# A change to a kernel

A Trainium2 kernel in Tile. Each change is traced through the code before it is run; then its result is given, and at the end why.

## The inputs

The reference program's inputs, by name, type and shape:

~~~text
x: float32 [4, 1024, 512]
ctx_1024: float32 [4, 1024, 512]
L0_xattn_Wq: float32 [512, 512]
L0_xattn_Wk: float32 [512, 512]
L0_xattn_Wv: float32 [512, 512]
L0_xattn_bv: float32 [512]
L0_xattn_Wo: float32 [512, 512]
L0_xattn_bo: float32 [512]
L0_ffn_controller: float32 [512, 32, 4]
L0_ffn_f1: float32 [512, 32, 4, 32]
L0_ffn_bias: float32 [32, 4, 32]
L0_ffn_f2: float32 [32, 4, 32, 512]
~~~

## The kernel

This version passes the check below.

~~~python
import math
from collections import deque
from contextlib import ExitStack
import concourse.bass as bass
import concourse.tile as tile
from concourse import mybir
from concourse.bass import ds, ts
from concourse.masks import make_identity
from concourse._compat import with_exitstack
F32 = mybir.dt.float32
BF16 = mybir.dt.bfloat16
AF = mybir.ActivationFunctionType
ALU = mybir.AluOpType
AX = mybir.AxisListType
PSUM = bass.MemoryType.PSUM
P = 128
EPS = 1e-5
NEG = -3.0e38
def layernorm_stats(nc, pool, x, n, eps_exp):
    stats = pool.tile([P, n, 6], F32, tag="ln_stats", name="ln_stats")
    mv = pool.tile([P, n, 2], F32, tag="ln_mv", name="ln_mv")
    rstd = pool.tile([P, n], F32, tag="ln_rstd", name="ln_rstd")
    for i in range(n):
        nc.vector.bn_stats(stats[:, i, :], x[:, i, :])
        nc.vector.bn_aggr(mv[:, i, :], stats[:, i, :])
    nc.vector.tensor_scalar_add(rstd, mv[:, :, 1], EPS)
    nc.gpsimd.tensor_tensor(rstd, rstd, eps_exp[:, :n], ALU.pow)
    return mv, rstd
@with_exitstack
def attention_phase(
    ctx: ExitStack, tc, consts, x, xT, ctxT, wqT, wkT, wvT, bv, woT, bo, ctrl, tie,
    x2_dram, stats_dram, inverse_dram, routed,
):
    nc = tc.nc
    ident, ident16, mhalf = consts
    B, D, S = ctxT.shape
    HD = 32
    NC = D // P
    NT = S // P
    R = P // HD
    HS = 512
    scale = 1.0 / math.sqrt(HD)
    NU = B * NC
    LARGE, SMALL, TURN = 0.86, 0.11, 0.2
    now, dve, act, bank = [0.0], [0.0], [0.0], [0.0]
    read = deque([0.0] * 3)
    def given(engine, cost):
        engine[0] = max(engine[0], now[0] + 0.2) + cost
        return engine[0]
    def scores_free():
        return max(read[0], read[1]) + 0.1
    def scores_given(work, engine, cost):
        now[0] = max(now[0], scores_free()) + work
        for _ in range(2):
            read.popleft()
            read.append(given(engine, cost))
    compute = {
        mybir.EngineType.PE, mybir.EngineType.DVE, mybir.EngineType.Activation, mybir.EngineType.Pool
    }
    ordered = ExitStack()
    ordered.enter_context(tc.manual_schedule(engines=compute | {mybir.EngineType.SP}))
    opool = ctx.enter_context(tc.tile_pool(name="attn_out", bufs=1))
    units = ExitStack()
    wpool = units.enter_context(tc.tile_pool(name="attn_w", bufs=1))
    cpool = units.enter_context(tc.tile_pool(name="attn_ctx", bufs=3))
    kvpool = units.enter_context(tc.tile_pool(name="attn_kv", bufs=3))
    qpool = units.enter_context(tc.tile_pool(name="attn_q", bufs=2))
    ppool = units.enter_context(tc.tile_pool(name="attn_p", bufs=6))
    apool = units.enter_context(tc.tile_pool(name="attn_acc", bufs=4))
    spool = units.enter_context(tc.tile_pool(name="attn_small", bufs=2))
    ps_s = units.enter_context(tc.tile_pool(name="ps_s", bufs=3, space=PSUM))
    ps_av = units.enter_context(tc.tile_pool(name="ps_av", bufs=1, space=PSUM))
    ps_m = units.enter_context(tc.tile_pool(name="ps_m", bufs=1, space=PSUM))
    weights = {}
    def load_weight(key, src):
        w = (opool if key == "o" else wpool).tile([P, NC, D], F32, tag=f"w_{key}", name=f"w_{key}")
        nc.sync.dma_start(w, src.rearrange("(c p) n -> p c n", p=P))
        weights[key] = w
    cts, xnTs = {}, {}
    def load_ctx(b, half):
        ct = cpool.tile([P, NC, HS], F32, tag="ct", name=f"ct_{b}_{half}")
        nc.sync.dma_start(ct, ctxT[b, :, ts(half, HS)].rearrange("(c p) t -> p c t", p=P))
        cts[b, half] = ct
    def load_step(b, half):
        load_ctx(b, half)
        return
        yield
    aside, pieces_left = deque(), {}
    def later(name, cost, work, front=False):
        pieces_left[name] = (cost, work)
        if front:
            aside.appendleft(name)
        else:
            aside.append(name)
    def finish(*names):
        for name in names:
            if name in pieces_left:
                cost, work = pieces_left.pop(name)
                work()
                given(dve, cost)
    def beside(budget):
        while aside and budget > 0:
            name = aside.popleft()
            if name in pieces_left:
                budget -= pieces_left[name][0]
                finish(name)
    x_t = x.rearrange("b (h t p) d -> b h p t d", p=P, t=4)
    def ln_steps(b):
        held, ready, stats = {}, {}, {}
        def load(half):
            if half == 0:
                xnTs[b] = qpool.tile([P, NC, S], F32, tag="xnT", name=f"xnT_{b}", bufs=1)
            xt = qpool.tile([P, 4, D], F32, tag="xt", name=f"xt_{b}_{half}", bufs=1)
            nc.sync.dma_start(xt, x_t[b, half])
            held[half] = xt
        def measure(half, i):
            if i == 0:
                stats[half] = (
                    spool.tile([P, 6], F32, tag="ln_stats", name=f"ln_stats_{b}_{half}"),
                    spool.tile([P, 4, 2], F32, tag="ln_mv", name=f"ln_mv_{b}_{half}"),
                    spool.tile([P, 4], F32, tag="ln_rstd", name=f"ln_rstd_{b}_{half}"),
                )
            st, mv, rstd = stats[half]
            nc.vector.bn_stats(st, held[half][:, i, :])
            nc.vector.bn_aggr(mv[:, i, :], st)
            if i == 3:
                nc.vector.tensor_scalar_add(rstd, mv[:, :, 1], EPS)
                nc.gpsimd.tensor_tensor(rstd, rstd, mhalf, ALU.pow)
        def center(t):
            half, i = divmod(t, 4)
            st, mv, rstd = stats[half]
            xn = ppool.tile([P, 2, HS], F32, tag="pr", name=f"xn_{b}_{t}")[:, 0]
            nc.vector.tensor_scalar(
                xn, held[half][:, i, :], mv[:, i, 0:1], rstd[:, i : i + 1],
                ALU.subtract, ALU.mult,
            )
            ready[t] = xn
        def prepare(half):
            for i in range(4):
                later(("m", b, half, i), 1.0, lambda i=i: measure(half, i))
            later(("pow", b, half), 1.0, lambda: None)
            later(("c", b, half), 0.6, lambda: center(4 * half))
        def step(t):
            half = t // 4
            finish(*(("m", b, half, i) for i in range(4)), ("c", b, half))
            if t % 4 < 3:
                center(t + 1)
                given(dve, 0.6)
            xn = ready.pop(t)
            px = single([P, NC, P], f"px_{b}_{t}")
            for c in range(NC):
                nc.tensor.transpose(px[:, c, :], xn[:, ts(c, P)], ident)
            yield 4 * SMALL, act, 0.6
            nc.scalar.copy(xnTs[b][:, :, ts(t, P)], px)
        return load, prepare, step
    def ln_rows(b):
        stats = {}
        def load(half):
            xt = qpool.tile([P, 4, D], F32, tag="xt", name=f"xt_{b}_{half}", bufs=1)
            nc.sync.dma_start(xt, x_t[b, half])
            mv = spool.tile([P, 2, 4], F32, tag="ln_both", name=f"ln_both_{b}_{half}")
            stats[half] = (xt, mv)
        def measure(half, i):
            xt, mv = stats[half]
            st = spool.tile([P, 6], F32, tag="ln_stats", name=f"ln_stats_{b}_{half}_{i}")
            nc.vector.bn_stats(st, xt[:, i, :])
            nc.vector.bn_aggr(mv[:, :, i], st)
            if i == 3:
                nc.vector.tensor_scalar_add(mv[:, 1], mv[:, 1], EPS)
                nc.gpsimd.tensor_tensor(mv[:, 1], mv[:, 1], mhalf, ALU.pow)
                nc.sync.dma_start(
                    stats_dram[2 * b + half].rearrange("s (i p) -> p s i", p=P), mv
                )
                if half == 0:
                    load(1)
        load(0)
        for half in range(2):
            for i in range(4):
                later(("m", b, half, i), 1.0, lambda half=half, i=i: measure(half, i))
    def ln_turned(b):
        both = {}
        xnTs[b] = qpool.tile([P, NC, S], F32, tag="xnT", name=f"xnT_{b}", bufs=1)
        nc.sync.dma_start(xnTs[b], xT[b].rearrange("(c p) t -> p c t", p=P))
        def spread_stats(half):
            both[half] = qpool.tile([P, 2, HS], F32, tag="both", name=f"both_{b}_{half}", bufs=1)
            nc.sync.dma_start(both[half], stats_dram[2 * b + half].partition_broadcast(P))
        def normalize_chunk(half, c):
            xn = xnTs[b][:, c, ts(half, HS)]
            nc.vector.tensor_tensor(xn, xn, both[half][:, 0], ALU.subtract)
            nc.vector.tensor_tensor(xn, xn, both[half][:, 1], ALU.mult)
            if half == 0 and c == NC - 1:
                spread_stats(1)
        finish(*(("m", b, half, i) for half in range(2) for i in range(4)))
        spread_stats(0)
        for half in range(2):
            later(("wait", b, half), 0.9, lambda: None)
            for c in range(NC):
                later(("n", b, half, c), 1.3, lambda half=half, c=c: normalize_chunk(half, c))
    def ln_step_turned(b):
        ln_turned(b)
        return
        yield
    ks, vs, qs = {}, {}, {}
    first = [True]
    def single(shape, name):
        if first[0]:
            return ps_s.tile(shape, F32, tag="sc", name=name)
        return ps_m.tile(shape, F32, tag="pm", name=name)
    def kq_steps(u):
        b, hc = divmod(u, NC)
        def k_step(half):
            if half == 0:
                ks[u] = kvpool.tile([P, S], F32, tag="kT", name=f"kT_{u}")
            pk = single([P, HS], f"pk_{u}_{half}")
            for c in range(NC):
                nc.tensor.matmul(
                    pk, lhsT=weights["k"][:, c, ts(hc, P)], rhs=cts[b, half][:, c, :],
                    start=(c == 0), stop=(c == NC - 1),
                )
                yield (LARGE,) if c < NC - 1 else (LARGE, act, 0.6)
            nc.scalar.copy(ks[u][:, ts(half, HS)], pk)
        def q_step(half):
            if b:
                finish(*(("n", b, h, c) for h in range(half + 1) for c in range(NC)))
            if half == 0:
                qs[u] = kvpool.tile([P, S], F32, tag="qT", name=f"qT_{u}")
            pq = single([P, HS], f"pq_{u}_{half}")
            for c in range(NC):
                nc.tensor.matmul(
                    pq, lhsT=weights["q"][:, c, ts(hc, P)], rhs=xnTs[b][:, c, ts(half, HS)],
                    start=(c == 0), stop=(c == NC - 1),
                )
                yield (LARGE,) if c < NC - 1 else (LARGE, act, 0.6)
            nc.scalar.activation(qs[u][:, ts(half, HS)], pq, AF.Copy, scale=scale)
        return [q_step(0), q_step(1)], [k_step(0), k_step(1)]
    def v_steps(u):
        b, hc = divmod(u, NC)
        def v_step(half):
            if half == 0:
                vs[u] = kvpool.tile([P, NT, P], F32, tag="v", name=f"v_{u}", bufs=2)
            pv = single([P, 4, P], f"pv_{u}_{half}")
            for t in range(4):
                for c in range(NC):
                    nc.tensor.matmul(
                        pv[:, t, :], lhsT=cts[b, half][:, c, ts(t, P)],
                        rhs=weights["v"][:, c, ts(hc, P)],
                        start=(c == 0), stop=(c == NC - 1),
                    )
                yield (LARGE,) if t < 3 else (LARGE, dve, 0.7)
            nc.vector.tensor_tensor(
                vs[u][:, ts(half, 4), :], pv,
                bv_sb[:, ts(hc, P)].unsqueeze(1).to_broadcast([P, 4, P]), ALU.add,
            )
        return [v_step(0), v_step(1)]
    atTs = {}
    residuals = {}
    def load_residual(b, t):
        finish(("row", b, t - 3), ("row", b - 1, t + 5))
        xt = opool.tile([P, D], F32, tag="xr", name=f"xr_{b}_{t}", bufs=3)
        nc.sync.dma_start(xt, x[b, ts(t, P), :])
        nc.gpsimd.tensor_tensor(xt, xt, bo_sb, ALU.add)
        residuals[b, t] = xt
    moments = opool.tile([P, B * NT, 2], F32, tag="moments", name="moments")
    def measure_row(b, t, x2):
        st = opool.tile([P, 6], F32, tag="row_stats", name=f"row_stats_{b}_{t}", bufs=2)
        nc.vector.bn_stats(st, x2)
        nc.vector.bn_aggr(moments[:, b * NT + t, :], st)
    def o_step(b, t, ahead=None):
        if (b, t) not in residuals:
            load_residual(b, t)
        if ahead:
            load_residual(*ahead)
        finish(*(("at", b * NC + c, t // 4) for c in range(NC)))
        po = ps_m.tile([P, D], F32, tag="pm", name=f"po_{b}_{t}")
        for c in range(NC):
            nc.tensor.matmul(
                po, lhsT=atTs[b * NC + c][:, ts(t, P)], rhs=weights["o"][:, c, :],
                start=(c == 0), stop=(c == NC - 1),
            )
            yield (LARGE,) if c < NC - 1 else (LARGE, dve, 0.7)
        xt = residuals.pop((b, t))
        nc.vector.tensor_tensor(xt, po, xt, ALU.add)
        nc.sync.dma_start(x2_dram[ds(b * S + t * P, P), :], xt)
        later(("row", b, t), 0.9, lambda: measure_row(b, t, xt), front=True)
    masks = []
    for name, base in (("first", 0), ("strict", -1)):
        m = wpool.tile([P, P], BF16, tag=f"mask_{name}", name=f"mask_{name}")
        nc.gpsimd.memset(m, 0.0)
        nc.gpsimd.affine_select(
            out=m, in_=m, compare_op=ALU.is_ge, fill=NEG, base=base,
            pattern=[[-(P + 2), P]], channel_multiplier=P + 1,
        )
        masks.append(m)
    ones16 = wpool.tile([P, P], BF16, tag="ones16", name="ones16")
    nc.gpsimd.memset(ones16, 1.0)
    pick = wpool.tile([P, 4, HD], F32, tag="pick", name="pick")
    nc.gpsimd.memset(pick, 0.0)
    for g in range(4):
        for m in range(g, HD, 4):
            nc.gpsimd.memset(pick[:, g, m : m + 1], 1.0)
    mxs_tiles = []
    for n in range(2):
        m = wpool.tile([P, 4, R, HD], BF16, tag=f"mxs{n}", name=f"mxs{n}")
        nc.vector.memset(m, 0.0)
        mxs_tiles.append(m)
    nms, mxTs = {}, {}
    pieces = [(i, c0, min(HS, (i + 1) * P - c0)) for i in range(NT) for c0 in range(0, (i + 1) * P, HS)]
    def score_piece(u, k):
        i, c0, n = pieces[k]
        kT, qT = ks[u], qs[u]
        half = i // 4
        if (u, half) not in nms:
            nms[u, half] = spool.tile([P, 2, 4, R], F32, tag=f"nm{half}", name=f"nm_{u}_{half}")
        nm = nms[u, half]
        scs = [
            ps_s.tile([P, 2, HS], F32, tag="sc", name=f"sc_{u}_{k}_{g}") for g in range(2)
        ]
        diag = c0 + n == (i + 1) * P
        for r in range(R):
            rr = ds(r * HD, HD)
            nc.tensor.matmul(
                scs[r // 2][:, r % 2, :n], lhsT=qT[rr, ts(i, P)], rhs=kT[rr, ds(c0, n)],
                start=True, stop=not diag,
            )
        if diag:
            for r in range(R):
                nc.tensor.matmul(
                    scs[r // 2][:, r % 2, ds(n - P, P)], lhsT=ident16,
                    rhs=masks[0 if i == 0 else 1], start=False, stop=True,
                )
        scores_given(LARGE * n / HS + (0.45 if diag else 0.1), dve, 0.15 + 2.1e-3 * n)
        for g in range(2):
            nc.vector.tensor_reduce(
                nm[:, c0 // HS, i % 4, ts(g, 2)], scs[g][:, :, :n], AX.X, ALU.max, negate=True
            )
    def split_maxima(u, half):
        nm = nms.pop((u, half))
        mxs = mxs_tiles[half]
        n = nm[:, 0]
        rest = spool.tile([P, 4, R], F32, tag="rest", name=f"rest_{u}_{half}")
        def first_two():
            if half == 1:
                nc.vector.tensor_tensor(n, n, nm[:, 1], ALU.min)
            nc.vector.tensor_copy(mxs[:, :, :, 0], n)
            nc.vector.tensor_tensor(rest, n, mxs[:, :, :, 0], ALU.subtract)
            nc.vector.tensor_copy(mxs[:, :, :, 1], rest)
        def third():
            nc.vector.tensor_tensor(rest, rest, mxs[:, :, :, 1], ALU.subtract)
            nc.vector.tensor_copy(mxs[:, :, :, 2], rest)
            soon.append((now[0] + 1.5, turn()))
        def turn():
            pt = ps_m.tile([P, 4, P], BF16, tag="pm", name=f"pmx_{u}_{half}")
            for i in range(4):
                nc.tensor.transpose(pt[:, i, :], mxs[:, i].rearrange("p r m -> p (r m)"), ident16)
            yield 0.3, dve, 0.4
            mxT = spool.tile(
                [P, HS], BF16, tag=f"mxT{half}", name=f"mxT_{u}_{half}", bufs=1 + half
            )
            nc.vector.tensor_copy(mxT, pt.rearrange("p i q -> p (i q)"))
            mxTs[u, half] = mxT
        later(("split", u, half, 1), 0.7, third, front=True)
        later(("split", u, half, 0), 0.9, first_two, front=True)
    blocks = [(h, j) for h in range(2) for j in range(4 * (h + 1))]
    prs, accs, avs = {}, {}, {}
    def first_query(h, j):
        return max(0, j - 4 * h) * P
    def key_block(u, k):
        h, j = blocks[k]
        kT, qT, mxT = ks[u], qs[u], mxTs[u, h]
        q0 = first_query(h, j)
        n = HS - q0
        scs = [
            ps_s.tile([P, 2, HS], F32, tag="sc", name=f"st_{u}_{k}_{g}") for g in range(2)
        ]
        for r in range(R):
            rr = ds(r * HD, HD)
            nc.tensor.matmul(
                scs[r // 2][:, r % 2, :n], lhsT=kT[rr, ts(j, P)],
                rhs=qT[rr, ds(h * HS + q0, n)], start=True, stop=False,
            )
        for r in range(R):
            rr = ds(r * HD, HD)
            nc.tensor.matmul(
                scs[r // 2][:, r % 2, :n], lhsT=ones16[rr, :], rhs=mxT[rr, ds(q0, n)],
                start=False, stop=True,
            )
        scores_given(1.07 * n / HS + 0.22, act, 0.2 + 1.8e-3 * n)
        prs[u, k] = []
        for g in range(2):
            pr = ppool.tile([P, 2, HS], F32, tag="pr", name=f"pr_{u}_{k}_{g}")
            nc.scalar.activation(pr[:, :, :n], scs[g][:, :, :n], AF.Exp)
            if j >= 4 * h:
                d = pr[:, :, :P]
                nc.gpsimd.affine_select(
                    out=d, in_=d, compare_op=ALU.is_ge, fill=0.0, base=0 if j == 0 else -1,
                    pattern=[[0, 2], [P + 1, P]], channel_multiplier=-(P + 2),
                )
            prs[u, k].append(pr)
    def add_sums(u, k, g, engine):
        h, j = blocks[k]
        q0 = first_query(h, j)
        n = HS - q0
        pr = prs[u, k][g]
        if j == 1:
            acc = apool.tile([P, 2, HS], F32, tag="acc", name=f"acc_{u}_{h}_{g}")
            accs[u, h, g] = acc
            before = prs[u, k - 1][g]
            if q0:
                engine.tensor_copy(acc[:, :, :q0], before[:, :, :q0])
            engine.tensor_tensor(acc[:, :, q0:], before[:, :, q0:], pr[:, :, :n], ALU.add)
        elif j > 1:
            acc = accs[u, h, g][:, :, q0:]
            engine.tensor_tensor(acc, acc, pr[:, :, :n], ALU.add)
        if engine is nc.vector and j:
            given(dve, 0.1 + 2.2e-3 * n)
    def weigh_values(u, k):
        h, j = blocks[k]
        q0 = first_query(h, j)
        last = 4 * (h + 1) - 1
        if j == 0:
            avs[u, h] = ps_av.tile([P, HS], F32, tag="av", name=f"av_{u}_{h}")
        pr = prs[u, k]
        for r in range(R):
            rr = ds(r * HD, HD)
            nc.tensor.matmul(
                avs[u, h][rr, q0:], lhsT=vs[u][:, j, rr], rhs=pr[r // 2][:, r % 2, : HS - q0],
                start=(j == 0), stop=(j == last),
            )
        now[0] += LARGE * (HS - q0) / HS + 0.14
        if j == last:
            given(act, 0.6)
            finish(("at", u - 1 + h, 1 - h))
            raw = qpool.tile([P, HS], F32, tag="raw", name=f"raw_{u}_{h}", bufs=1)
            nc.scalar.copy(raw, avs.pop((u, h)))
            avs[u, h] = raw
        if k:
            prs.pop((u, k - 1), None)
    def normalize(u, h):
        def multiply(rows):
            if h == 0:
                atTs[u] = opool.tile([P, S], F32, tag="atT", name=f"atT_{u}", bufs=7)
            nc.vector.tensor_tensor(atTs[u][:, ts(h, HS)], avs.pop((u, h)), rows, ALU.mult)
        pd = ps_m.tile([P, P], F32, tag="pm", name=f"pd_{u}_{h}")
        for g in range(4):
            for r in range(R):
                nc.tensor.matmul(
                    pd[ds(r * HD, HD), :], lhsT=pick[:, g, :],
                    rhs=accs[u, h, r // 2][:, r % 2, ts(g, P)],
                    start=(g == 0), stop=(g == 3),
                )
        yield 0.9, dve, 1.0
        rd = spool.tile([P, P], F32, tag="rd", name=f"rd_{u}_{h}")
        nc.vector.reciprocal(rd, pd)
        if (u, h) != (NU - 1, 1):
            n = 2 * u + h
            nc.sync.dma_start(inverse_dram[ts(n, P), :], rd)
            rows = qpool.tile([P, 4, P], F32, tag="inverse", name=f"inverse_{u}_{h}", bufs=1)
            for r in range(R):
                nc.sync.dma_start(
                    rows[ds(r * HD, HD), :, :],
                    inverse_dram[ds(n * P + r * HD, 4), :].partition_broadcast(HD),
                )
            later(("at", u, h), 0.8, lambda: multiply(rows.rearrange("p g q -> p (g q)")), front=True)
            later(("wait", u, h), 0.9, lambda: None, front=True)
            return
        spread = ppool.tile([P, 2, HS], F32, tag="pr", name="spread")[:, 0].rearrange(
            "p (g c) -> p g c", g=4
        )
        for g in range(4):
            nc.vector.tensor_copy(
                spread[:, g, :].rearrange("p (r m) -> p r m", m=HD),
                ident.rearrange("p (r m) -> p r m", m=HD)[:, :, g : g + 1].to_broadcast(
                    [P, R, HD]
                ),
            )
        yield None
        pb = ps_m.tile([P, 4, P], F32, tag="pm", name=f"pb_{u}_{h}")
        for g in range(4):
            nc.tensor.matmul(pb[:, g, :], lhsT=spread[:, g, :], rhs=rd, start=True, stop=True)
        yield 4 * 2 * SMALL, dve, 0.7
        multiply(pb.rearrange("p g q -> p (g q)"))
    fill, soon, done = deque(), deque(), set()
    open_step, backlog = [None], [0.0]
    RESERVE = 5.0
    def run(step):
        for part in step:
            if part:
                now[0] += part[0]
    def advance(step):
        part = next(step, None)
        if part is None:
            return False
        now[0] += part[0]
        if len(part) == 1:
            return True
        bank[0] = given(part[1], part[2])
        more = next(step, "end")
        if more is None:
            soon.append((now[0] + 1.5, step))
        return False
    def choose(force):
        for i in range(len(soon)):
            if soon[i][0] <= now[0] or (force and not fill):
                step = soon[i][1]
                del soon[i]
                return step
        return fill.popleft() if fill else None
    def slot(slots_left, until=0.0):
        goal = backlog[0] - max(0.0, backlog[0] - RESERVE) / slots_left
        if backlog[0] > goal or now[0] < until:
            now[0] += TURN
        while backlog[0] > goal or now[0] < until:
            if open_step[0] is None:
                if now[0] < bank[0]:
                    return
                open_step[0] = choose(False)
                if open_step[0] is None:
                    return
            if not advance(open_step[0]):
                open_step[0] = None
    def one_part():
        if open_step[0] is None:
            open_step[0] = choose(True)
        if not advance(open_step[0]):
            open_step[0] = None
    def named(steps, *names):
        def noted(step, name):
            for part in step:
                if part:
                    backlog[0] -= part[0]
                yield part
            done.add(name)
        for step, name in zip(steps, names):
            fill.append(noted(step, name))
    def ensure(*names):
        while not done.issuperset(names):
            one_part()
    ln_load, ln_prepare, ln_step = ln_steps(0)
    load_ctx(0, 0)
    load_weight("k", wkT)
    ln_load(0)
    load_weight("v", wvT)
    bv_sb = wpool.tile([P, D], F32, tag="bv", name="bv_sb")
    nc.sync.dma_start(bv_sb, bv.partition_broadcast(P))
    load_weight("q", wqT)
    load_ctx(0, 1)
    q_first, k_first = kq_steps(0)
    v_first = v_steps(0)
    for half in range(2):
        ln_prepare(half)
        beside(1e9)
        run(k_first[half])
        run(v_first[half])
        for t in range(4 * half, 4 * half + 4):
            run(ln_step(t))
        if half == 0:
            ln_load(1)
            load_weight("o", woT)
            bo_sb = opool.tile([P, D], F32, tag="bo", name="bo_sb")
            nc.sync.dma_start(bo_sb, bo.partition_broadcast(P))
        run(q_first[half])
    first[0] = False
    def o_todo(b, t0, t1):
        return [o_step(b, t, ahead=(b, t + 1) if t + 1 < NT else None) for t in range(t0, t1)]
    def add(kind, u, steps, cost=4 * LARGE, first=0):
        backlog[0] += cost * len(steps)
        named(steps, *((kind, u, first + n) for n in range(len(steps))))
    STEPS = len(blocks)
    LAG = 2
    pending, sums = deque(), deque()
    for half in range(2):
        done.update((kind, 0, half) for kind in "qkv")
    for u in range(-1, NU):
        b, hc = divmod(u, NC)
        q_todo, k_todo = kq_steps(u + 2) if u + 2 < NU else ([], [])
        v_todo = v_steps(u + 1) if 0 < u + 1 < NU else []
        more = 0 <= b < B - 1
        rows, r0 = [], 0
        if b > 0:
            if hc == 0:
                load_residual(b - 1, 0)
            ends = (3, 6, 8, 8) if more else (2, 4, 7, 8)
            r0 = ends[hc - 1] if hc else 0
            rows = o_todo(b - 1, r0, ends[hc])
        if more and hc == 0:
            ln_rows(b + 1)
        add("q", u + 2, q_todo[:1] if more and hc == 2 else q_todo)
        if more and hc == 1:
            load_ctx(b + 1, 0)
            add("t", b + 1, [ln_step_turned(b + 1)], 0.0)
        add("v", u + 1, v_todo)
        if more and hc == 2:
            add("c", b + 1, [load_step(b + 1, 1)], 0.0)
            add("k", u + 2, k_todo[:1])
            add("o", b - 1, rows, first=r0)
            add("k", u + 2, k_todo[1:], first=1)
            add("q", u + 2, q_todo[1:], first=1)
        else:
            add("k", u + 2, k_todo)
            add("o", b - 1, rows, first=r0)
        for k in range(STEPS):
            if u + 1 < NU:
                if k in (0, 4):
                    ensure(("q", u + 1, k // 4), ("k", u + 1, k // 4))
                score_piece(u + 1, k)
                if k == 4:
                    split_maxima(u + 1, 0)
                if k == STEPS - 1:
                    split_maxima(u + 1, 1)
            weighed = False
            slot(2 * (STEPS - k), scores_free() if u >= 0 else 0.0)
            if u >= 0 and len(pending) == LAG and now[0] < scores_free():
                pending.popleft()()
                weighed = True
            if u >= 0:
                h, j = blocks[k]
                finish(("split", u, h, 0), ("split", u, h, 1))
                while (u, h) not in mxTs:
                    one_part()
                key_block(u, k)
            if sums:
                sums.popleft()()
            beside(0.9)
            if len(pending) == LAG and not weighed:
                pending.popleft()()
            if u >= 0:
                def add_first(u=u, k=k):
                    add_sums(u, k, 0, nc.vector)
                def weigh(u=u, k=k):
                    h, j = blocks[k]
                    ensure(("v", u, j // 4))
                    weigh_values(u, k)
                    if j == 4 * (h + 1) - 1:
                        if h == 0 and NC <= u and u % NC == NC - 1:
                            ensure(("o", u // NC - 1, NT - 1))
                        soon.append((now[0], normalize(u, h)))
                add_sums(u, k, 1, nc.gpsimd)
                sums.append(add_first)
                pending.append(weigh)
            slot(2 * (STEPS - k) - 1, scores_free() if u + 1 < NU else 0.0)
    while sums:
        sums.popleft()()
    while pending:
        pending.popleft()()
    while soon or fill or open_step[0]:
        one_part()
    beside(1e9)
    ordered.close()
    units.close()
    ctx.enter_context(tc.manual_schedule(engines=compute))
    ES, T = P, 32
    QN = 4
    NQ = B * S // (QN * P)
    rpool = ctx.enter_context(tc.tile_pool(name="route", bufs=2, reuse_waits="tile"))
    lpool = ctx.enter_context(tc.tile_pool(name="route_last", bufs=2, reuse_waits="tile"))
    xpool = ctx.enter_context(tc.tile_pool(name="route_x", bufs=2, reuse_waits="tile"))
    ps_o = ctx.enter_context(tc.tile_pool(name="ps_ro", bufs=2, space=PSUM, reuse_waits="tile"))
    ps_x = ctx.enter_context(tc.tile_pool(name="ps_rx", bufs=3, space=PSUM, reuse_waits="tile"))
    ps_l = ctx.enter_context(tc.tile_pool(name="ps_rl", bufs=2, space=PSUM, reuse_waits="tile"))
    xn_dram, perm_dram, permT_dram = routed
    ctrl_sb = rpool.tile([P, NC, ES], F32, tag="ctrl", name="ctrl_sb", bufs=1)
    nc.sync.dma_start(ctrl_sb, ctrl.rearrange("(c p) e -> p c e", p=P))
    tie_sb = rpool.tile([P, T], F32, tag="tie", name="tie_sb", bufs=1)
    nc.sync.dma_start(tie_sb, tie)
    rstd = opool.tile([P, B * NT], F32, tag="rstd", name="rstd")
    tokens, turned, chosen = {}, {}, {}
    LAST = NQ - NT // QN
    def load_tokens(q):
        if q < LAST:
            tokens[q] = xpool.tile([P, QN, D], F32, tag="x2", name=f"x2_{q}")
            nc.sync.dma_start(
                tokens[q], x2_dram[ts(q, QN * P), :].rearrange("(t p) d -> p t d", p=P)
            )
    def last_row(t):
        q, i = LAST + t // QN, t % QN
        if i == 0:
            tokens[q] = lpool.tile([P, QN, D], F32, tag="x2l", name=f"x2_{q}")
        if t + 1 < NT:
            load_residual(B - 1, t + 1)
        po = ps_o.tile([P, D], F32, tag="po", name=f"po_{B - 1}_{t}")
        for c in range(NC):
            nc.tensor.matmul(
                po, lhsT=atTs[(B - 1) * NC + c][:, ts(t, P)], rhs=weights["o"][:, c, :],
                start=(c == 0), stop=(c == NC - 1),
            )
        x2 = tokens[q][:, i, :]
        nc.vector.tensor_tensor(x2, po, residuals.pop((B - 1, t)), ALU.add)
        nc.sync.dma_start(x2_dram[ds((B - 1) * S + t * P, P), :], x2)
        measure_row(B - 1, t, x2)
    def roots(q0, q1):
        r = rstd[:, q0 * QN : q1 * QN]
        nc.vector.tensor_scalar_add(r, moments[:, q0 * QN : q1 * QN, 1], EPS)
        for q in range(q0, q1):
            rq = rstd[:, ts(q, QN)]
            nc.gpsimd.tensor_tensor(rq, rq, mhalf, ALU.pow)
    def normalize_tokens(q):
        for i in range(QN):
            xn, t = tokens[q][:, i, :], q * QN + i
            nc.vector.tensor_scalar(
                xn, xn, moments[:, t, 0:1], rstd[:, t : t + 1], ALU.subtract, ALU.mult
            )
        nc.sync.dma_start(
            xn_dram[ts(q, QN * P), :].rearrange("(t p) d -> p t d", p=P), tokens[q]
        )
    def turn_tokens(q, i):
        if i == 0:
            turned[q] = rpool.tile([P, NC, QN * P], F32, tag="xnT", name=f"xnT2_{q}")
        px = ps_x.tile([P, NC, P], F32, tag="px", name=f"px2_{q}_{i}")
        for c in range(NC):
            nc.tensor.transpose(px[:, c, :], tokens[q][:, i, ts(c, P)], ident)
        nc.scalar.copy(turned[q][:, :, ts(i, P)], px)
    def choose_tokens(q):
        pl = ps_l.tile([ES, QN * P], F32, tag="pl", name=f"pl_{q}")
        for c in range(NC):
            nc.tensor.matmul(
                pl, lhsT=ctrl_sb[:, c, :], rhs=turned[q][:, c, :],
                start=(c == 0), stop=(c == NC - 1),
            )
        ng = QN * P // T
        lg = rpool.tile([ES, ng, T], F32, tag="lg", name=f"lg_{q}")
        mx = rpool.tile([ES, ng], F32, tag="mx", name=f"mx_{q}")
        nc.vector.tensor_tensor(
            lg, pl.rearrange("e (g t) -> e g t", t=T),
            tie_sb.unsqueeze(1).to_broadcast([ES, ng, T]), ALU.add,
        )
        nc.vector.tensor_reduce(mx, lg, AX.X, ALU.max)
        nc.vector.tensor_tensor(lg, lg, mx.unsqueeze(2).to_broadcast([ES, ng, T]), ALU.is_equal)
        chosen[q] = lg.rearrange("e g t -> e (g t)")
        nc.sync.dma_start(permT_dram[:, ts(q, QN * P)], chosen[q])
    def return_choice(q):
        pp = ps_x.tile([P, QN, ES], F32, tag="px", name=f"pp_{q}")
        for i in range(QN):
            nc.tensor.transpose(pp[:, i, :], chosen[q][:, ts(i, P)], ident)
        perm = rpool.tile([P, QN, ES], F32, tag="perm", name=f"perm_{q}")
        nc.scalar.copy(perm, pp)
        nc.sync.dma_start(
            perm_dram[ts(q, QN * P), :].rearrange("(t p) e -> p t e", p=P), perm
        )
    load_tokens(0)
    load_tokens(1)
    load_residual(B - 1, 0)
    roots(0, LAST)
    normalize_tokens(0)
    for n in range(NQ + 2):
        for i in range(QN):
            if n < NQ:
                turn_tokens(n, i)
            if i == 1 and 0 < n <= NQ:
                choose_tokens(n - 1)
        if n + 2 < LAST:
            load_tokens(n + 2)
        if n + 1 < NQ:
            normalize_tokens(n + 1)
        if n > 1:
            return_choice(n - 2)
        for t in range(2 * n, min(2 * n + 2, NT)):
            last_row(t)
        if 2 * n + 2 == NT:
            roots(LAST, NQ)
@with_exitstack
def ffn_phase(ctx: ExitStack, tc, consts, x2_dram, routed, f1, biasT, f2, out):
    nc = tc.nc
    ident, _, mhalf = consts
    N, D = x2_dram.shape
    ES, F, T = 128, 32, 32
    G = N // T
    NT = N // P
    NC = D // P
    NQ = ES // 4
    GH = G // 2
    xn_dram, perm_dram, permT_dram = routed
    def pool(stack, name, bufs, **kwargs):
        return stack.enter_context(tc.tile_pool(name=name, bufs=bufs, reuse_waits="tile", **kwargs))
    keep = pool(ctx, "ffn_keep", 1)
    inner = keep.tile([P, NQ, G], F32, tag="inner", name="inner")
    bias_sb = keep.tile([P, NQ], F32, tag="bias", name="bias_sb")
    nc.sync.dma_start(bias_sb, biasT)
    with ExitStack() as first:
        dpools = [pool(first, "ffn_disp1", 1)]
        f1pool = pool(first, "ffn_f1", 4)
        xpool = pool(first, "ffn_rows", 3)
        ppool = pool(first, "ffn_perm", 1)
        dpools.insert(0, pool(first, "ffn_disp0", 1))
        ps_d = pool(first, "ps_d", 4, space=PSUM)
        ps_i = pool(first, "ps_i", 4, space=PSUM)
        TH = NT // 2
        NK = 8
        QB = NQ // NK
        perms = ppool.tile([P, NT, ES], F32, tag="perm", name="perm")
        perm_v = perm_dram.rearrange("(t p) e -> p t e", p=P)
        xn_v = xn_dram.rearrange("(t p) d -> p t d", p=P)
        def load_rows(c, half):
            xn = xpool.tile([P, TH, P], F32, tag="xn", name=f"xn_{c}_{half}")
            nc.sync.dma_start(xn, xn_v[:, ts(half, TH), ts(c, P)])
            return xn
        def load_f1(c, k):
            f1k = f1pool.tile([P, 2 * QB * P], F32, tag="f1", name=f"f1_{c}_{k}")
            nc.sync.dma_start(f1k, f1[ts(c, P), ts(k, 2 * QB * P)])
            return f1k
        def dispatch(c, xn, disp, tb):
            half, tb = divmod(tb, 4)
            disp_v = disp[:, :, ts(half, GH)].rearrange("p e (r t) -> p r e t", r=4)
            pds = [
                ps_d.tile([P, 4, ES], F32, tag="pd", name=f"pd_{half}_{c}_{tb}_{r}")
                for r in range(4)
            ]
            for i in range(4):
                t = tb * 4 + i
                for r in range(4):
                    nc.tensor.matmul(
                        pds[r][:, i, :],
                        lhsT=xn[ts(r, T), t, :],
                        rhs=perms[ts(r, T), half * TH + t, :],
                        start=True, stop=True,
                    )
            for r in range(4):
                dst = disp_v[:, r, :, ts(tb, 4)]
                src = pds[r].rearrange("p t e -> p e t")
                if r % 2 == 0:
                    nc.vector.tensor_copy(dst, src)
                else:
                    nc.scalar.copy(dst, src)
        def products(c, disp, f1k, k):
            pi = ps_i.tile([P, QB, G], F32, tag="pi", name=f"pi_{c}_{k}")
            for q in range(QB):
                nq = k * QB + q
                for j in range(4):
                    nc.tensor.matmul(
                        pi[ts(j, F), q, :],
                        lhsT=f1k[:, ds(((k % 2 * QB + q) * 4 + j) * F, F)],
                        rhs=disp[:, 16 * (nq // 4) + 4 * j + nq % 4, :],
                        start=True, stop=True,
                    )
            part = inner[:, ts(k, QB), :]
            if c == 0:
                for q in range(QB):
                    nq = k * QB + q
                    nc.scalar.activation(
                        inner[:, nq, :], pi[:, q, :], AF.Identity, bias=bias_sb[:, nq : nq + 1]
                    )
            else:
                nc.vector.tensor_tensor(part, pi, part, ALU.add)
            if c == NC - 1:
                nc.scalar.activation(part, part, AF.Relu)
        before = None
        order = {mybir.EngineType.PE, mybir.EngineType.DVE, mybir.EngineType.Activation}
        with tc.manual_schedule(engines=order):
            for c in range(NC + 1):
                if c < NC:
                    disp = dpools[c % 2].tile([P, ES, G], F32, tag="disp", name=f"disp_{c}")
                for n in range(NK):
                    if c < NC:
                        if c == 0 and n % 4 == 0:
                            half = n // 4
                            nc.sync.dma_start(
                                perms[:, ts(half, TH), :], perm_v[:, ts(half, TH), :]
                            )
                        if n % 4 == 0:
                            xn = load_rows(c, n // 4)
                        dispatch(c, xn, disp, n)
                    if c:
                        if n % 2 == 0:
                            f1k = load_f1(c - 1, n // 2)
                        products(c - 1, before, f1k, n)
                before = disp
    with ExitStack() as second:
        ypool = pool(second, "ffn_y", 1)
        tpool = pool(second, "ffn_permT", 1)
        f2pool = pool(second, "ffn_f2", 12)
        xpool = pool(second, "ffn_x", 8)
        ytpool = pool(second, "ffn_yT", 1)
        ps_y = pool(second, "ps_y", 6, space=PSUM)
        ps_o = pool(second, "ps_o", 2, space=PSUM)
        permT = tpool.tile([ES, N], F32, tag="permT", name="permT")
        nc.sync.dma_start(permT, permT_dram)
        DQ, NM = f2.shape[0], f2.shape[1]
        DW = D // DQ
        x2_v = x2_dram.rearrange("(a t p) d -> a p t d", p=P, t=4)
        out_v = out.rearrange("(a t p) d -> a p t d", p=P, t=4)
        def evict(on_vector, dst, src):
            if on_vector:
                nc.vector.tensor_copy(dst, src)
            else:
                nc.scalar.copy(dst, src)
        def second_layer(dq, m, y):
            f2t = f2pool.tile([P, 4, DW], F32, tag="f2", name=f"f2_{dq}_{m}")
            nc.sync.dma_start(f2t, f2[dq, m])
            pys = [ps_y.tile([G, 4, DW], F32, tag="py", name=f"py_{dq}_{m}_{j}") for j in range(4)]
            for i in range(4):
                for j in range(4):
                    nc.tensor.matmul(
                        pys[j][:, i, :], lhsT=inner[ts(j, F), 4 * m + i, :],
                        rhs=f2t[ts(j, F), i, :], start=True, stop=True,
                    )
            for j in range(4):
                evict(
                    j == 0 or (j == 2 and dq == 0), y[:, :, ds(16 * m + 4 * j, 4)],
                    pys[j].rearrange("g i d -> g d i"),
                )
        def turn(dq, k, y, yT):
            pt = ps_y.tile([ES, 4, G], F32, tag="py", name=f"pt_{dq}_{k}")
            for i in range(4):
                nc.tensor.transpose(pt[:, i, :], y[:, 4 * k + i, :], ident)
            evict(k % 2 == 0, yT[:, :, ts(k, 4)], pt.rearrange("e i g -> e g i"))
        def combine(dq, a, yT):
            xt = xpool.tile([P, 4, DW], F32, tag="xr", name=f"xr_{dq}_{a}")
            nc.sync.dma_start(xt, x2_v[a, :, :, ts(dq, DW)])
            po = ps_o.tile([P, 4, DW], F32, tag="po", name=f"po2_{dq}_{a}")
            for i in range(4):
                t = 4 * a + i
                for r in range(4):
                    nc.tensor.matmul(
                        po[ts(r, T), i, :], lhsT=permT[:, ds(t * P + r * T, T)],
                        rhs=yT[:, (t // 16) * GH + r * 16 + t % 16, :], start=True, stop=True,
                    )
            nc.vector.tensor_tensor(xt, po, xt, ALU.add)
            nc.gpsimd.dma_start(out_v[a, :, :, ts(dq, DW)], xt)
        yT = None
        order = {mybir.EngineType.PE, mybir.EngineType.DVE, mybir.EngineType.Activation}
        with tc.manual_schedule(engines=order):
            for dq in range(DQ + 1):
                before = yT
                if dq < DQ:
                    y = ypool.tile([G, DW, ES], F32, tag="y", name=f"y_{dq}")
                for m in range(NM):
                    if dq < DQ:
                        second_layer(dq, m, y)
                    if dq:
                        combine(dq - 1, m, before)
                if dq < DQ:
                    yT = ytpool.tile([ES, G, DW], F32, tag="yT", name=f"yT_{dq}")
                    for k in range(DW // 4):
                        turn(dq, k, y, yT)
@with_exitstack
def xattn_ffn(ctx: ExitStack, tc, x, xT, ctxT, wqT, wkT, wvT, bv, woT, bo, ctrl, f1, biasT, f2, tie, out):
    nc = tc.nc
    B, S, D = x.shape
    N = B * S
    cpool = ctx.enter_context(tc.tile_pool(name="consts", bufs=1))
    dram = ctx.enter_context(tc.tile_pool(name="scratch", bufs=1, space=bass.MemoryType.DRAM))
    ident = cpool.tile([P, P], F32, tag="ident", name="ident")
    make_identity(nc, ident)
    ident16 = cpool.tile([P, P], BF16, tag="ident16", name="ident16")
    nc.vector.tensor_copy(ident16, ident)
    mhalf = cpool.tile([P, 4], F32, tag="mhalf", name="mhalf")
    nc.gpsimd.memset(mhalf, -0.5)
    consts = (ident, ident16, mhalf)
    x2_dram = dram.tile([N, D], F32, tag="x2d", name="x2_dram")
    stats_dram = dram.tile([2 * B, 2, S // 2], F32, tag="statsd", name="stats_dram")
    inverse_dram = dram.tile([2 * B * (D // P) * P, P], F32, tag="inversed", name="inverse_dram")
    routed = (
        dram.tile([N, D], F32, tag="xn2d", name="xn2_dram"),
        dram.tile([N, P], F32, tag="permd", name="perm_dram"),
        dram.tile([P, N], F32, tag="permTd", name="permT_dram"),
    )
    attention_phase(
        tc, consts, x, xT, ctxT, wqT, wkT, wvT, bv, woT, bo, ctrl, tie,
        x2_dram, stats_dram, inverse_dram, routed,
    )
    ffn_phase(tc, consts, x2_dram, routed, f1, biasT, f2, out)
def kernel(**inputs):
    import numpy as np
    import concourse.bacc as bacc
    from concourse.bass_utils import run_bass_kernel_spmd
    a = {k.replace("L0_", ""): np.asarray(v) for k, v in inputs.items()}
    B, S, D = a["x"].shape
    tie = np.arange(32, dtype=np.float32) * (np.float32(1e-6) / np.float32(31))
    arrays = {
        "x": a["x"],
        "xT": a["x"].transpose(0, 2, 1),
        "ctxT": a["ctx_1024"].transpose(0, 2, 1),
        "wqT": a["xattn_Wq"].T,
        "wkT": a["xattn_Wk"].T,
        "wvT": a["xattn_Wv"].T,
        "bv": a["xattn_bv"],
        "woT": a["xattn_Wo"].T,
        "bo": a["xattn_bo"],
        "ctrl": a["ffn_controller"].reshape(D, 8, 4, 4).transpose(0, 1, 3, 2).reshape(D, 128),
        "f1": a["ffn_f1"].reshape(D, 4096),
        "biasT": a["ffn_bias"].reshape(32, 128).T,
        "f2": a["ffn_f2"].reshape(8, 4, 128, 4, 128).transpose(3, 0, 2, 1, 4),
        "tie": np.broadcast_to(tie, (128, 32)),
    }
    arrays = {f"in_{k}_dram": np.ascontiguousarray(v) for k, v in arrays.items()}
    nc = bacc.Bacc("TRN2", target_bir_lowering=False, num_devices=1)
    args = [
        nc.dram_tensor(k, v.shape, mybir.dt.from_np(v.dtype), kind="ExternalInput").ap()
        for k, v in arrays.items()
    ]
    out = nc.dram_tensor("out_dram", (B * S, D), F32, kind="ExternalOutput").ap()
    with tile.TileContext(nc) as tc:
        xattn_ffn(tc, *args, out)
    r = run_bass_kernel_spmd(nc, [arrays], core_ids=[0])
    return r.results[0]["out_dram"].reshape(B, S, D)
~~~

## The check

Each version is built for the chip and then run in the instruction-level simulator with its race detector on. The run must end, and the outputs must be finite and agree with the reference within bounds. A version can fail by a data race, a semaphore race, a deadlock, NaN or inf, wrong values, a read of memory that it has not written, or a refusal by the build. The simulator fills memory that was never written with NaN and refuses most reads of bytes that still belong to an earlier tile. Tile gives a tile its slot at its first write; tiles of one tag take their slots in the order in which the code first writes them, while other ready work may be reordered; a deadlock over slots is found when the kernel is built.

## Change 1, to the kernel above

~~~diff
--- before.py
+++ after.py
@@ -261,6 +261,13 @@
         nc.gpsimd.tensor_tensor(xt, xt, bo_sb, ALU.add)
         residuals[b, t] = xt
     moments = opool.tile([P, B * NT, 2], F32, tag="moments", name="moments")
+    rstd = opool.tile([P, B * NT], F32, tag="rstd", name="rstd")
+    def roots(t0, t1):
+        r = rstd[:, t0:t1]
+        nc.vector.tensor_scalar_add(r, moments[:, t0:t1, 1], EPS)
+        for t in range(t0, t1, 4):
+            rt = rstd[:, ds(t, 4)]
+            nc.gpsimd.tensor_tensor(rt, rt, mhalf, ALU.pow)
     def measure_row(b, t, x2):
         st = opool.tile([P, 6], F32, tag="row_stats", name=f"row_stats_{b}_{t}", bufs=2)
         nc.vector.bn_stats(st, x2)
@@ -429,8 +436,8 @@
         now[0] += LARGE * (HS - q0) / HS + 0.14
         if j == last:
             given(act, 0.6)
-            finish(("at", u - 1 + h, 1 - h))
-            raw = qpool.tile([P, HS], F32, tag="raw", name=f"raw_{u}_{h}", bufs=1)
+            finish(("at", u - 1, h))
+            raw = qpool.tile([P, HS], F32, tag="raw", name=f"raw_{u}_{h}", bufs=2)
             nc.scalar.copy(raw, avs.pop((u, h)))
             avs[u, h] = raw
         if k:
@@ -588,6 +595,11 @@
         if more and hc == 1:
             load_ctx(b + 1, 0)
             add("t", b + 1, [ln_step_turned(b + 1)], 0.0)
+        if b > 1 and hc == 0:
+            finish(*(("row", b - 2, t) for t in range(NT)))
+            for half in range(2):
+                t0 = (b - 2) * NT + 4 * half
+                later(("roots", t0), 0.3, lambda t0=t0: roots(t0, t0 + 4))
         add("v", u + 1, v_todo)
         if more and hc == 2:
             add("c", b + 1, [load_step(b + 1, 1)], 0.0)
@@ -634,8 +646,11 @@
                         if h == 0 and NC <= u and u % NC == NC - 1:
                             ensure(("o", u // NC - 1, NT - 1))
                         soon.append((now[0], normalize(u, h)))
-                add_sums(u, k, 1, nc.gpsimd)
-                sums.append(add_first)
+                if u < NU - 1:
+                    add_sums(u, k, 1, nc.gpsimd)
+                    sums.append(add_first)
+                else:
+                    sums.append(lambda u=u, k=k: (add_first(u, k), add_sums(u, k, 1, nc.vector)))
                 pending.append(weigh)
             slot(2 * (STEPS - k) - 1, scores_free() if u + 1 < NU else 0.0)
     while sums:
@@ -651,9 +666,9 @@
     ES, T = P, 32
     QN = 4
     NQ = B * S // (QN * P)
+    xpool = ctx.enter_context(tc.tile_pool(name="route_x", bufs=2, reuse_waits="tile"))
     rpool = ctx.enter_context(tc.tile_pool(name="route", bufs=2, reuse_waits="tile"))
     lpool = ctx.enter_context(tc.tile_pool(name="route_last", bufs=2, reuse_waits="tile"))
-    xpool = ctx.enter_context(tc.tile_pool(name="route_x", bufs=2, reuse_waits="tile"))
     ps_o = ctx.enter_context(tc.tile_pool(name="ps_ro", bufs=2, space=PSUM, reuse_waits="tile"))
     ps_x = ctx.enter_context(tc.tile_pool(name="ps_rx", bufs=3, space=PSUM, reuse_waits="tile"))
     ps_l = ctx.enter_context(tc.tile_pool(name="ps_rl", bufs=2, space=PSUM, reuse_waits="tile"))
@@ -662,7 +677,6 @@
     nc.sync.dma_start(ctrl_sb, ctrl.rearrange("(c p) e -> p c e", p=P))
     tie_sb = rpool.tile([P, T], F32, tag="tie", name="tie_sb", bufs=1)
     nc.sync.dma_start(tie_sb, tie)
-    rstd = opool.tile([P, B * NT], F32, tag="rstd", name="rstd")
     tokens, turned, chosen = {}, {}, {}
     LAST = NQ - NT // QN
     def load_tokens(q):
@@ -687,12 +701,6 @@
         nc.vector.tensor_tensor(x2, po, residuals.pop((B - 1, t)), ALU.add)
         nc.sync.dma_start(x2_dram[ds((B - 1) * S + t * P, P), :], x2)
         measure_row(B - 1, t, x2)
-    def roots(q0, q1):
-        r = rstd[:, q0 * QN : q1 * QN]
-        nc.vector.tensor_scalar_add(r, moments[:, q0 * QN : q1 * QN, 1], EPS)
-        for q in range(q0, q1):
-            rq = rstd[:, ts(q, QN)]
-            nc.gpsimd.tensor_tensor(rq, rq, mhalf, ALU.pow)
     def normalize_tokens(q):
         for i in range(QN):
             xn, t = tokens[q][:, i, :], q * QN + i
@@ -739,8 +747,8 @@
     load_tokens(0)
     load_tokens(1)
     load_residual(B - 1, 0)
-    roots(0, LAST)
     normalize_tokens(0)
+    roots((B - 2) * NT, (B - 1) * NT)
     for n in range(NQ + 2):
         for i in range(QN):
             if n < NQ:
@@ -756,7 +764,7 @@
         for t in range(2 * n, min(2 * n + 2, NT)):
             last_row(t)
         if 2 * n + 2 == NT:
-            roots(LAST, NQ)
+            roots((B - 1) * NT, B * NT)
 @with_exitstack
 def ffn_phase(ctx: ExitStack, tc, consts, x2_dram, routed, f1, biasT, f2, out):
     nc = tc.nc
~~~

### Trace

1. The hunks in order.
 - `rstd` ([P, B*NT] in `opool`) and `roots(t0, t1)` move next to `moments`; the index unit becomes row tiles.
 - In `weigh_values`, `finish(("at", u - 1 + h, 1 - h))` becomes `finish(("at", u - 1, h))`, and tag `raw` in `qpool` goes from `bufs=1` to `bufs=2`.
 - At `b > 1 and hc == 0`, the rows of batch b-2 are finished and two `roots` pieces are queued.
 - For the last unit, group 1 of the sums moves from GpSimd to VectorE and is deferred with group 0.
 - `xpool` is opened before `rpool`.
 - The old `rstd` and `roots` go; `roots(0, LAST)` becomes `roots((B - 2) * NT, (B - 1) * NT)`, and the last call becomes `roots((B - 1) * NT, B * NT)`.

2. Shapes. The `f2` reshape ends in 4 × 128, so D = 512 and NC = 4. Two halves of 512 give S = 1024 and NT = 8. In the second phase, `NK = 8` blocks of four tiles give 32 row tiles, so B = 4, NU = 16, NQ = 8, LAST = 6.

3. Does `roots` read rows of `moments` before they are written? At u = 8 batch 0 is needed. `ensure(("o", u // NC - 1, NT - 1))` at u = 7 forced its output steps, each of which ends in `later(("row", b, t), ...)`. The added `finish` then emits whatever rows remain. At u = 12 the same holds for batch 1, forced at u = 11. Batch 2 is forced at u = 15, and `beside(1e9)` drains its rows before the routing part. Batch 3 follows `last_row(6)` and `last_row(7)` at n = 3. Every column has its writer first.

4. Does `normalize_tokens(0)` read `rstd` before its write? It reads columns 0 to 3, written by the batch 0 pieces queued at u = 8 and drained at the latest by `beside(1e9)`. Columns 16 to 23 are written before the loop and first read at n = 3; columns 24 to 31 are written at n = 3 and read from n = 5. The pow operand `rstd[:, ds(t, 4)]` matches `mhalf` of [P, 4] and is in SBUF, legal for GpSimd. Closed.

5. Sums of the last unit: does the lambda catch a later `add_first`? It does bind the name late, but passes `u, k` explicitly, so the values are right. For k = 1, it runs in iteration 2 and reads `prs[15, 0]`; that entry is popped only by the weighing of block 1 in iteration 3. The six `pr` slots hold blocks k-1, k and k+1, as group 0 already needs. Normalizing half 0 is queued in iteration 5, after the sums of block 3 ran in iteration 4. Closed.

6. Can `multiply` for half 1 now run before half 0 has made `atTs[u]`? The old `finish` forced half 0 at the end of half 1; the new one does not. For a middle unit, half 0 is weighed at k = 5 and half 1 at k = 1 of the next unit, and `beside(0.9)` takes `wait` in one trip and `at` in another. For u = 15, after the key block at time T the first score read ends no earlier than about T + 1.32, so `scores_free()` is at least about T + 1.42. One full weighing takes PE to T + 1.0. The first slot of k = 6 to 8 therefore opens the queued normalization once `now` passes `bank`, leaving trips before k = 11 for `wait` and `at`. The order holds by this timing. The same spacing keeps the single `inverse` slot free.

7. Is `raw` with two slots consistent? The tile of (u, h) needs one of the two slots free; the tile two before it is that of (u-1, h), whose reader is exactly `("at", u - 1, h)`, finished just before. The order is sound; the added bytes remain to be counted.

8. Space in the attention phase, per partition, with all of these pools open together and small tiles rounded to 32 bytes:
 - constants: 512 + 256 + 32 = 800;
 - `attn_out`: `w_o` 8192, `bo` 2048, `atT` 7 × 4096 = 28672, `xr` 6144, `moments` 256, `row_stats` 64, `rstd` 128: 45504;
 - `attn_w`: three weights 24576, `bv` 2048, masks 512, `ones16` 256, `pick` 512, `mxs` 2048: 29952;
 - `attn_ctx`: 3 × 8192 = 24576;
 - `attn_kv`: 12288 + 12288 + 8192 = 32768;
 - `attn_q`: `xnT` 16384, `xt` 8192, `both` 4096, `raw` 2 × 2048 = 4096, `inverse` 2048: 34816;
 - `attn_p`: 6 × 4096 = 24576;
 - `attn_acc`: 4 × 4096 = 16384;
 - `attn_small`: the four `ln_` tags 256, `nm0` and `nm1` 512, `rest` 128, `mxT0` 1024, `mxT1` 2048, `rd` 1024: 4992.
 Running: 800, 46304, 76256, 100832, 133600, 168416, 192992, 209376, 214368.

9. Against the limit. The Trainium skill's page on SBUF gives 224 KiB active per partition less a 16 KiB descriptor scratch, about 208 KiB or 212992 bytes. The earlier code, with one `raw` slot and the same `rstd`, sums to 212320 and fits with 672 bytes left. Change 1 adds 2048 bytes and lands 1376 bytes over. Without the 32-byte rounding the sum falls by only about 140 bytes, still over. No hunk shrinks a pool that is open at that time.

10. Does moving `xpool` offset this? It is opened after `units.close()`, so it reorders a later, smaller phase. It moves which old bytes the token loads overlay; Tile tracks those releases per tile under `reuse_waits="tile"`. It returns nothing to the attention phase.

11. Weighing. The order of accesses closes in every place tested; the thinnest is the half order of step 6. The space total is certain on every schedule and met at the build, ahead of any run. The remaining doubt is that the page's limit is approximate and the margin is 1376 bytes. Forecast: the build refuses the kernel for lack of SBUF, caused by the second `raw` slot.

Verdict before the run: the build refuses it (chance of passing: 27 in 100).

### Result

The version was refused by the build.

~~~text
ValueError: Not enough space for pool "attn_small" with 4.875 kb per partition, max_allocated=0 in MemoryType.SB. There was 3.375 kb per partition left
  Pool allocated at kernel.py:70
  line 1000, in kernel: xattn_ffn(tc, *args, out)
~~~

## Trying a fix

Step 9 found this fault, and step 8 gives the 4992 bytes that the message prints as 4.875 kb for `attn_small`. The 3.375 kb left are 3456 bytes, so the shortfall is 1536. `bufs=2` on `raw` set it off. Spare slots inside `attn_small` can pay, leaving `raw` intact.

~~~diff
--- before.py
+++ after.py
@@ -119,5 +119,5 @@
                     spool.tile([P, 6], F32, tag="ln_stats", name=f"ln_stats_{b}_{half}"),
                     spool.tile([P, 4, 2], F32, tag="ln_mv", name=f"ln_mv_{b}_{half}"),
-                    spool.tile([P, 4], F32, tag="ln_rstd", name=f"ln_rstd_{b}_{half}"),
+                    spool.tile([P, 4], F32, tag="ln_rstd", name=f"ln_rstd_{b}_{half}", bufs=1),
                 )
             st, mv, rstd = stats[half]
@@ -362,5 +362,5 @@
             yield 0.3, dve, 0.4
             mxT = spool.tile(
-                [P, HS], BF16, tag=f"mxT{half}", name=f"mxT_{u}_{half}", bufs=1 + half
+                [P, HS], BF16, tag=f"mxT{half}", name=f"mxT_{u}_{half}", bufs=1
             )
             nc.vector.tensor_copy(mxT, pt.rearrange("p i q -> p (i q)"))
@@ -457,5 +457,5 @@
                 )
         yield 0.9, dve, 1.0
-        rd = spool.tile([P, P], F32, tag="rd", name=f"rd_{u}_{h}")
+        rd = spool.tile([P, P], F32, tag="rd", name=f"rd_{u}_{h}", bufs=1)
         nc.vector.reciprocal(rd, pd)
         if (u, h) != (NU - 1, 1):
~~~

One slot of `mxT1`, `rd` and `ln_rstd` returns 1024, 512 and 32 bytes: `attn_small` needs 3424 of 3456. Every old reader is emitted before the next write: `key_block(u, 11)` before `third` of unit u + 1, the `inverse_dram` store beside its `rd`, and all `center` calls of half 0 before half 1 is measured. The margin is only 32 bytes, and the build refusal may hide a fault in the timed order of the `at` pieces. Chance of passing: 84 in 100.

The patched version deadlocked.

~~~text
DeadlockException: Deadlock detected!
Tile xr_3_3_9527 (needed by I-9528, InstDMACopy from kernel.py::260) is waiting for a slot of tag 'xr' of pool 'attn_out' (bufs=3); all of that tag's slots are held by xr_3_0_9414, xr_3_1_9458, xr_3_2_9471.
Tile inverse_15_0_9217 (needed by I-9218, InstDMACopy from kernel.py::466) is waiting for a slot of tag 'inverse' of pool 'attn_q' (bufs=1); all of that tag's slots are held by inverse_14_1_9139.
Tile pr_15_11_0_9325 (needed by I-9326, InstActivation from kernel.py::398) is waiting for a slot of tag 'pr' of pool 'attn_p' (bufs=6); all of that tag's slots are held by pr_15_10_0_9303, pr_15_10_1_9306, pr_15_8_0_9256, pr_15_8_1_9259, pr_15_9_0_9281, pr_15_9_1_9284.
If the tiles on a line above must be live at the same time, raise bufs= for their tag or give some of them another tag.
  line 999, in kernel: with tile.TileContext(nc) as tc:
~~~

### A second try, on top of the first

The first try's fault is gone: the pools now fit, and a fault they hid shows. `inverse` has one slot, and `inverse_15_0` waits for `inverse_14_1`, whose reader is the piece `("at", 14, 1)`. The old `finish(("at", u - 1 + h, 1 - h))` emitted that piece when half 0 of unit 15 was weighed; change 1's line emits `("at", 14, 0)` there. `normalize(15, 0)` then puts its own pieces in front, so on VectorE `multiply` of (15, 0) precedes that of (14, 1). The first waits for the load, the load for the second. The sums behind them hold the `pr` tiles, and `last_row` cannot free `xr`. Step 6 trusted timing here. A repair can emit the preceding half's `at` before `normalize` takes the slot; the `raw` line can stay. Placed before the branch, it also orders the last unit's halves.

~~~diff
--- before.py
+++ after.py
@@ -459,4 +459,5 @@
         rd = spool.tile([P, P], F32, tag="rd", name=f"rd_{u}_{h}", bufs=1)
         nc.vector.reciprocal(rd, pd)
+        finish(("at", u - 1 + h, 1 - h))
         if (u, h) != (NU - 1, 1):
             n = 2 * u + h
~~~

The only reader of the previous `inverse` tile is now emitted before each new one is written, so the cycle cannot form, and half 0 makes `atTs[u]` before half 1 on any timing. `normalize` runs in half order, so the named piece is already queued or emitted. Its `raw` and `inverse` writers come earlier in the code, as does the last use of the old `atT` slot. No bytes are added. The remaining risk is another order that the deadlock hid. Chance of passing: 88 in 100.

The patched version passed the check.

The pass confirms that the shortage and the cycle are gone under the check; the patched version was not run on a chip. The added `finish` cures the `inverse` cycle and keeps both `raw` slots. `mxT1`, `rd` and `ln_rstd` give up their spare slots, and the preceding `multiply` can no longer be emitted after the next `normalize` takes its slot. The first try ran the three slot cuts without the added `finish`.

## Why change 1 failed

Two faults stood one behind the other. The first is space. All SBUF pools open together must fit in the partition; the build's message decides this, and the Trainium skill's page on SBUF supports it with about 208 KiB usable. Before the change, one `raw` slot protected the kernel: `attn_small` would have fitted with 512 bytes to spare. Moving `rstd` adds nothing, because its 128 bytes were already in `opool`.

The second is order. With one slot, the new tile waits for the last reader of the old one, so on an engine that keeps the order of the code that reader must not stand behind an instruction that needs the new tile. Here VectorE keeps that order, and the `front=True` queue can put the newer `multiply` first. The old `finish` in `weigh_values` prevented that as a side effect: it guarded `raw`, and `inverse` with it. A second `raw` slot removed the need for one guard and left the other tag bare.

On a chip. The build refuses this version, so no program exists and nothing reaches a chip.

The trace in hindsight. The forecast was right. Steps 8 and 9 decided it; the message confirms the 4992 bytes for `attn_small`.

Step 9 is false in three numbers. "lands 1376 bytes over": the message gives 4992 - 3456 = 1536. "fits with 672 bytes left": 512. "falls by only about 140 bytes": the padding is 16 for `mhalf`, 16 for `row_stats`, 16 for `ln_stats` and 32 for `ln_rstd`, 80 in all. The printed code does not explain the 160 bytes between its total and the message. Step 11 repeats the false 1376 bytes as its margin.

Step 6 rests on estimated timing. Its sentence "The same spacing keeps the single `inverse` slot free" is false: the deadlock of the first try shows that slot still held when unit 15 needed it. The trips of `beside(0.9)` did not emit the older piece in time. Half 1 of unit 15 did not come before half 0 in the first try either: without the added `finish` it traced to the exit of the `TileContext`, with no error at `atTs[u]`, which only half 0 makes. Step 7 is right about `raw`, but it tests that tag alone.

To carry over. When a change raises `bufs` for a tag, add that tile's bytes to all SBUF pools open at the same time and compare with the usable partition. Here one 2048-byte slot exceeded a slack of 512 bytes. When it also moves or relaxes a `finish`, list each tag that the old call protected: `inverse` kept one slot and needed its own.
